# A change to a kernel

A Trainium2 kernel in raw Bass. Each change is traced through the code before it is run; then its result is given, and at the end why.

## The inputs

From the reference program:

~~~python
kernel_name = 'mk_xattn_seq_d1_seqx_r8_237627'
_drawn_inputs = setup_inputs
def setup_inputs(seed: int=0):
    np.random.seed(seed)
    _w = jnp.asarray
    def _rec_inputs():
        import jax
        import jax.numpy as jnp
        _rk = jax.random.key(seed)
        x = -0.0002928 + 1 * jax.random.normal(jax.random.fold_in(_rk, 1), (64, 64, 256), jnp.float32)
        _lenS = 64 - jax.random.randint(jax.random.fold_in(_rk, 7), (64,), 0, max(1, 64 // 4) + 1, jnp.int32)
        _lenS2 = 64 - jax.random.randint(jax.random.fold_in(_rk, 8), (64,), 0, max(1, 64 // 4) + 1, jnp.int32)
        _ctx_2048P = jax.random.normal(jax.random.fold_in(_rk, 11), (64, 16, 256), jnp.float32)
        _ctx_2048c = jax.random.dirichlet(jax.random.fold_in(_rk, 511), 0.3 * jnp.ones((16,), jnp.float32), (64, 64))
        _ctx_2048t = jnp.einsum('bsk,bkd->bsd', _ctx_2048c, _ctx_2048P)
        _ctx_2048t = _ctx_2048t * jax.lax.rsqrt(jnp.mean(jnp.square(_ctx_2048t)) + 1e-12) * 0.953939
        ctx_2048 = -1.39393e-06 + 0.999914 * (_ctx_2048t + 0.3 * jax.random.normal(jax.random.fold_in(_rk, 611), (64, 64, 256), jnp.float32))
        return (x, ctx_2048)
    x, ctx_2048 = _rec_inputs()
    def _L0_xattn_setup():
        import jax, jax.numpy as jnp
        import numpy as np
        N, C, S, S2, H, CTX = (4, 64, 256, 256, 8, 64)
        EPS = 1e-05
        key = jax.random.key(seed)
        ks = jax.random.split(key, 6)
        sd = lambda fan: 1.0 / np.sqrt(fan)
        return {'input': jax.random.normal(ks[0], (N, C, S), jnp.float32), 'context': jax.random.normal(ks[1], (N, CTX, S2), jnp.float32), 'gamma': jnp.ones((C,), jnp.float32), 'beta': jnp.zeros((C,), jnp.float32), 'Wq': jax.random.normal(ks[2], (C * H, C), jnp.float32) * sd(C), 'bq': jnp.zeros((C * H,), jnp.float32), 'Wkv': jax.random.normal(ks[3], (C * H * 2, CTX), jnp.float32) * sd(CTX), 'bkv': jnp.zeros((C * H * 2,), jnp.float32), 'Wo': jax.random.normal(ks[4], (C, C * H), jnp.float32) * sd(C * H), 'bo': jnp.zeros((C,), jnp.float32)}
    _L0_xattn_all = _L0_xattn_setup()
    _L0_xattn_in = {k: v for k, v in _L0_xattn_all.items() if k in ('gamma', 'beta', 'Wq', 'bq', 'Wkv', 'bkv', 'Wo', 'bo')}
    del _L0_xattn_all
    return {'x': x, 'ctx_2048': ctx_2048, 'L0_xattn_gamma': _L0_xattn_in['gamma'], 'L0_xattn_beta': _L0_xattn_in['beta'], 'L0_xattn_Wq': _L0_xattn_in['Wq'], 'L0_xattn_bq': _L0_xattn_in['bq'], 'L0_xattn_Wkv': _L0_xattn_in['Wkv'], 'L0_xattn_bkv': _L0_xattn_in['bkv'], 'L0_xattn_Wo': _L0_xattn_in['Wo'], 'L0_xattn_bo': _L0_xattn_in['bo']}
def setup_inputs(seed=0):
    import zlib
    import numpy as np
    out = dict(_drawn_inputs(seed))
    spreads = {'L0_xattn_gamma': (1.0, 0.2),
     'L0_xattn_beta': (0.0, 0.1),
     'L0_xattn_bq': (0.0, 0.1),
     'L0_xattn_bkv': (0.0, 0.1),
     'L0_xattn_bo': (0.0, 0.1)}
    factors = {}
    for name, (base, spread) in spreads.items():
        noise = np.random.default_rng([zlib.crc32(name.encode()), seed]).standard_normal(out[name].shape)
        drawn = base * np.exp(spread * noise) if base else spread * noise
        out[name] = jnp.asarray(drawn.astype(out[name].dtype))
    for name, factor in factors.items():
        out[name] = (out[name] * factor).astype(out[name].dtype)
    return out
~~~

## The kernel

This version passes the check below. Lines that stand in the diff are not repeated here, as marked.

~~~python
from contextlib import ExitStack
import concourse.bass as bass
from concourse import mybir
F32 = mybir.dt.float32
F32R = mybir.dt.float32r
ALU = mybir.AluOpType
ACT = mybir.ActivationFunctionType
AX = mybir.AxisListType
B, C, S = 64, 64, 256
K, CK = 256, 64
H = 8
EPS = 1e-5
SCALE = float(C) ** -0.5
PS = 2
NPAIR = B // PS
UNITS = PS * H
# ... lines 17 to 55 stand in the diff
    def shift(self, n):
        return Pair(self.j, self.c + n)
    def exists(self):
        return not isinstance(self.j, int) or 0 <= self.c < NPAIR
    def first(self):
        return isinstance(self.j, int) and self.c == 0
    def parity(self):
        return self.c % 2
    def count(self, per_pair, k):
        return self.j * (2 * per_pair) + (per_pair * self.c + k)
    def dma_count(self, k):
        return self.j * 16 + 16 * (self.c // 2 + k)
    def rows(self):
        return self.j * (2 * PS) + PS * self.c
def of_step(pair, item):
    return (pair.shift(item // UNITS), item % UNITS)
def work(pair, order):
    for at, kind, item in in_order(order):
        owner = pair.shift(-int(at // UNITS))
        if owner.exists():
            yield kind, item, owner
def wait(eng, sem, value):
    if not isinstance(value, int) or value > 0:
        eng.wait_ge(sem, value)
def on_both_halves(vector):
    return vector.unsqueeze(0).broadcast_to([2, C])
def walk(eng, steps):
    steps(Pair(0, -1))
    steps(Pair(0, 0))
    with eng.Fori(0, (NPAIR - 2) // 2) as j:
        steps(Pair(j, 1))
        steps(Pair(j, 2))
    steps(Pair(0, NPAIR - 1))
    steps(Pair(0, NPAIR))
def build(nc, x, ctx, gamma, beta, Wq, bq, Wkv, bkv, Wo, bo, out):
    stack = ExitStack()
    with stack:
        def sb(name, shape, dt=F32):
            return stack.enter_context(nc.sbuf_tensor(name, shape, dt))
        def pb(name, shape):
            return stack.enter_context(nc.psum_tensor(name, shape, F32))
        def sem(name):
            return stack.enter_context(nc.semaphore(name))
        wq2 = sb("wq2", [128, HP, 2, C])
        wk = sb("wk", [128, HP, CK])
        wv2 = sb("wv2", [128, HP, 2, CK])
        wo = sb("wo", [C, H * C])
        bq_col = sb("bq_col", [128, HP])
        bv_col = sb("bv_col", [128, HP])
        bo2 = sb("bo2", [128, 1])
        gamma2 = sb("gamma2", [128, 1])
        beta_col = sb("beta_col", [C, 1])
# ... lines 108 to 121 stand in the diff
        minus_half = sb("minus_half", [128, PS])
        x2 = [sb(f"x2_{i}", [128, PS, S]) for i in range(2)]
        c2 = [sb(f"c2_{i}", [128, PS, K]) for i in range(2)]
        x_res = [sb(f"x_res_{i}", [128, S]) for i in range(2)]
        moments = sb("moments", [128, PS, 6])
        mean_var = sb("mean_var", [128, PS, 2])
        mean = sb("mean", [128, PS])
        centred = sb("centred", [128, PS])
        squared = sb("squared", [128, PS])
        spread = sb("spread", [128, PS])
# ... lines 132 to 151 stand in the diff
        qk_loaded = sem("qk_loaded")
        weights_loaded = sem("weights_loaded")
        x_loaded = [sem(f"x_loaded_{i}") for i in range(2)]
        c_loaded = [sem(f"c_loaded_{i}") for i in range(2)]
        x_res_loaded = [sem(f"x_res_loaded_{i}") for i in range(2)]
        y_free = [sem(f"y_free_{i}") for i in range(2)]
        consts_ready = sem("consts_ready")
        w_mm = sem("w_mm")
        w_act = sem("w_act")
        w_dve = sem("w_dve")
        moments_ready = sem("moments_ready")
        mean_var_ready = sem("mean_var_ready")
        mean_summed = sem("mean_summed")
        centred_ready = sem("centred_ready")
        squared_ready = sem("squared_ready")
        spread_ready = sem("spread_ready")
        var_summed = sem("var_summed")
# ... lines 169 to 182 stand in the diff
        recip_ready = sem("recip_ready")
        probs_ready = sem("probs_ready")
        probs_turned = sem("probs_turned")
        probs_t_act = sem("probs_t_act")
        probs_t_dve = sem("probs_t_dve")
        values_summed = sem("values_summed")
        values_ready = sem("values_ready")
        attended = sem("attended")
        y_ready = sem("y_ready")
        ACT_EVACS = [u for u in range(UNITS) if u not in DVE_EVACS]
        def probs_t_wait(eng, pair, unit):
            if unit in DVE_EVACS:
                order = sorted(DVE_EVACS)
                wait(eng, probs_t_dve, pair.count(len(order), order.index(unit) + 1))
            else:
                wait(eng, probs_t_act, pair.count(len(ACT_EVACS), ACT_EVACS.index(unit) + 1))
        qk_weights = [(gamma2[:, :], on_both_halves(gamma))] + [
            (wq2[:, :, i, :], Wq.rearrange("(p r) c -> r p c", r=128)) for i in range(2)]
        out_weights = [(wo[:, :], Wo), (bv_col[:, :], bkv[H * C:2 * H * C].rearrange("(p r) -> r p", r=128)),
                       (bo2[:, :], on_both_halves(bo))]
        k_weights = [(wk[:, :, :], Wkv[0:H * C, :].rearrange("(p r) c -> r p c", r=128))]
        v_weights = [(beta_col[:, :], beta.unsqueeze(1)), (bq_col[:, :], bq.rearrange("(p r) -> r p", r=128))] + [
            (wv2[:, :, i, :], Wkv[H * C:2 * H * C, :].rearrange("(p r) c -> r p c", r=128)) for i in range(2)]
        QK_DMAS = len(qk_weights) + len(k_weights)
        OTHER_DMAS = len(out_weights) + len(v_weights)
        def load_weights(eng, weights, loaded):
            for dst, src in weights:
                eng.dma_start(dst, src, allow_slow_non_contiguous=True).then_inc(loaded, 16)
        block = stack.enter_context(nc.Block())
        @block.sync
        def _(sync):
            def load_x(pair, row):
                p = pair.parity()
                src = x[bass.ds(row, PS), :, :].rearrange("s c q -> c s q")
                for half in range(2):
                    sync.dma_start(x2[p][64 * half:64 * half + 64, :, :], src).then_inc(x_loaded[p], 16)
            def load_c(pair, row):
                p = pair.parity()
                src = ctx[bass.ds(row, PS), :, :].rearrange("s c q -> c s q")
                for half in range(2):
                    sync.dma_start(c2[p][64 * half:64 * half + 64, :, :], src).then_inc(c_loaded[p], 16)
            load_x(Pair(0, 0), 0)
            for p in range(2):
                sync.sem_inc(y_free[p], 16)
            load_weights(sync, k_weights, qk_loaded)
            load_c(Pair(0, 0), 0)
            load_weights(sync, v_weights, weights_loaded)
            load_x(Pair(0, 1), 2)
            load_c(Pair(0, 1), 2)
# ... lines 232 to 266 stand in the diff
                steps(Pair(j, 1))
                steps(Pair(j, 2))
            for c in range(NPAIR - 3, NPAIR + 1):
                steps(Pair(0, c))
            for p in range(2):
                sync.wait_ge(y_free[p], 16 * (NPAIR // 2 + 1))
        @block.tensor
        def _(pe):
            def query_key_products():
# ... lines 276 to 282 stand in the diff
                for p in range(HP):
                    mm = pe.transpose(turned[0][:, C * p:C * p + C], wo[:, 128 * p:128 * p + 128], ident[0:64, 0:64])
                mm.then_inc(w_mm, 1)
                pe.wait_ge(w_act, 3)
                for p in range(HP):
                    pe.matmul(turned[1][:, p:p + 1], qk[0:64, 2 * p:2 * p + 2, :], beta_col[:, :], start=True, stop=True)
                for p in range(HP):
                    for r in (0, 64):
# ... lines 291 to 300 stand in the diff
                                   wv2[r:r + 64, h // 2, :, :], wo_t2[r:r + 64, h // 2, 0, :], start=True, stop=True)
                mm.then_inc(w_mm, 1)
                for p in range(HP):
# ... lines 304 to 345 stand in the diff
                if owner.exists():
                    probs_t_wait(pe, owner, v)
                for kt in range(KT):
                    for qt in range(QT):
# ... lines 350 to 383 stand in the diff
                wait(pe, spread_ready, pair.count(1, 1))
                pe.matmul(misc[:, PS:2 * PS], ones[:, :], spread[:, :], start=True, stop=True
# ... lines 386 to 404 stand in the diff
                        sum_spreads(owner)
            pe.wait_ge(consts_ready, 4)
            walk(pe, steps)
        @block.scalar
        def _(act):
            def query_key_steps():
                act.wait_ge(qk_loaded, 16 * QK_DMAS)
# ... lines 412 to 426 stand in the diff
                    act.copy(u_t[:, i::2, :], turned[i][:, 0:HP * C].rearrange("r (p c) -> r p c", p=HP)
                             ).then_inc(w_act, 1)
            def copy_turned(pair, unit):
# ... lines 430 to 466 stand in the diff
                        copy_turned(owner, item)
                    else:
                        copy_values(owner, item)
            load_weights(act, qk_weights, qk_loaded)
            load_weights(act, out_weights, weights_loaded)
            walk(act, steps)
        @block.vector
        def _(dve):
            def query_key_steps():
# ... lines 476 to 523 stand in the diff
                for s in range(PS):
                    dve.bn_stats(moments[:, s, :], x2[p][:, s, :]).then_inc(moments_ready, 1)
            def channel_mean_var(pair):
                for s in range(PS):
                    dve.bn_aggr(mean_var[:, s, :], moments[:, s, :]).then_inc(mean_var_ready, 1)
            def channel_spread(pair):
                wait(dve, mean_summed, pair.count(1, 1))
                dve.tensor_copy(mean[:, :], misc[:, 0:PS]).then_inc(centred_ready, 1)
                dve.tensor_tensor(centred[:, :], mean_var[:, :, 0], misc[:, 0:PS], ALU.subtract
                                  ).then_inc(centred_ready, 1)
                wait(dve, centred_ready, pair.count(2, 2))
                dve.tensor_tensor(squared[:, :], centred[:, :], centred[:, :], ALU.mult).then_inc(squared_ready, 1)
                wait(dve, squared_ready, pair.count(1, 1))
                dve.tensor_tensor(spread[:, :], squared[:, :], mean_var[:, :, 1], ALU.add).then_inc(spread_ready, 1)
            def sample_variance(pair):
                wait(dve, var_summed, pair.count(1, 1))
                dve.tensor_scalar(variance[:, :], misc[:, PS:2 * PS], EPS, None, ALU.add).then_inc(variance_ready, 1)
# ... lines 541 to 573 stand in the diff
                        row_max(owner, item)
                    elif kind == "recip":
                        reciprocal(owner, item)
                    elif kind == "moments":
                        channel_moments(owner)
                        wait(dve, moments_ready, owner.count(2, 2))
                    elif kind == "mean_var":
                        channel_mean_var(owner)
                    elif kind == "spread":
                        channel_spread(owner)
                    elif kind == "sample_var":
# ... lines 585 to 592 stand in the diff
        @block.gpsimd
        def _(pool):
            pool.memset(ident[:, :], 0.0).then_inc(consts_ready, 1)
            pool.memset(ones[:, :], 1.0 / 128).then_inc(consts_ready, 1)
            pool.memset(minus_half[:, :], -0.5).then_inc(consts_ready, 1)
            pool.wait_ge(consts_ready, 3)
            pool.affine_select(out=ident[:, :], in_=ident[:, :], compare_op=ALU.not_equal, fill=1.0, base=0,
                               pattern=[[-1, 128]], channel_multiplier=1).then_inc(consts_ready, 1)
            def divide(pair, unit):
                wait(pool, recip_ready, pair.count(UNITS, unit + 1))
                p = probs[:, unit % PROBS, :, :]
                pool.tensor_tensor(p, p, recip[:, unit, :].unsqueeze(2).broadcast_to([128, QT, K]), ALU.mult
                                   ).then_inc(probs_ready, 1)
# ... lines 606 to 641 stand in the diff
    import numpy as np
    import concourse.bacc as bacc
    from concourse.bass_utils import run_bass_kernel_spmd
    nc = bacc.Bacc("TRN2", target_bir_lowering=False, num_devices=1)
    arrays, args = {}, []
    for name in _INS:
        a = np.ascontiguousarray(inputs[name])
        arrays[f"in_{name}"] = a
        args.append(nc.dram_tensor(f"in_{name}", a.shape, mybir.dt.from_np(a.dtype), kind="ExternalInput").ap())
    args.append(nc.dram_tensor("out", (B, C, S), F32, kind="ExternalOutput").ap())
    build(nc, *args)
    r = run_bass_kernel_spmd(nc, [arrays], core_ids=[0])
    return r.results[0]["out"]
~~~

## The check

Each version is built for the chip and then run in the instruction-level simulator with its race detector on. The run must end, and the outputs must be finite and agree with the reference within bounds. A version can fail by a data race, a semaphore race, a deadlock, NaN or inf, wrong values, a read of memory that it has not written, or a refusal by the build. The simulator fills memory that was never written with NaN and refuses most reads of bytes that still belong to an earlier tile.

## Change 1, to the kernel above

~~~diff
--- before.py
+++ after.py
@@ -17,39 +17,41 @@
 QT = S // 128
 KT = K // 128
 HP = H // 2
-FILL_BANKS = 4
+FILL_PAIRS = 2
 PT_BANKS = 2
 PROBS = 8
 PROBS_T = 8
 DVE_EVACS = frozenset(range(0, UNITS, 2))
 def every(kind, at, count, distance=1.0):
     return [(at + distance * i, kind, i) for i in range(count)]
-PROJ, VALUES, DISTANCE = -8.57, -4.16, 1.87
-PE_ORDER = (every("scores", -3.69, UNITS) + every("proj", PROJ, HP, 4) + every("turn", 1.26, UNITS)
-            + every("attend", 4.1, H, PS) + every("values", VALUES, PS * KT, DISTANCE)
+STEPS = UNITS // 2
+SCORES, PROJ, VALUES = -4.4, -9.2, -6.3
+PE_ORDER = (every("scores", SCORES, STEPS, 2) + [(PROJ, "proj", 0), (PROJ + 4.9, "proj", 1)] + every("turn", 1.26, UNITS)
+            + every("attend", 6.1, HP, 4) + every("values", VALUES, KT, 4)
             + [(-13.42, "mean", 0), (-11.99, "var", 0)])
-ACT_ORDER = (every("t_hi", PROJ + 0.21, HP, 4) + every("exp", -2.39, UNITS)
+ACT_ORDER = ([(PROJ + 0.4, "t_even", 0), (PROJ + 5.4, "t_even", 1)] + every("exp", -2.39, UNITS)
              + [work for work in every("copy", 1.27, UNITS) if work[2] not in DVE_EVACS]
-             + every("values", VALUES + 0.38, PS * KT, DISTANCE))
-DVE_ORDER = (every("t_lo", PROJ + 1.08, HP, 4) + every("max", -3.24, UNITS) + every("recip", -1.98, UNITS)
+             + [(VALUES + 1.1, "values", 0), (VALUES + 5.0, "values", 1)])
+DVE_ORDER = ([(PROJ + 0.6, "t_odd", 0), (PROJ + 5.6, "t_odd", 1)] + every("max", -3.24, UNITS) + every("recip", -1.98, UNITS)
              + [work for work in every("copy", 0.93, UNITS) if work[2] in DVE_EVACS]
              + [(-15.75, "moments", 0), (-14.01, "mean_var", 0), (-13.2, "spread", 0),
-                (-12.47, "sample_var", 0), (-11.46, "norm", 0), (-7.73, "c_hi", 0), (18.63, "result", 0)])
-POOL_ORDER = every("divide", -1.67, UNITS) + [(-12.79, "root", 0), (-11.54, "x_lo", 0), (-7.21, "c_lo", 0)]
-SYNC_ORDER = (every("t_hi", PROJ + 0.21 + 0.5, HP, 4) + every("t_lo", PROJ + 1.08 + 1.0, HP, 4)
-              + [(-11.46 + 1.0, "load_x", 0), (-7.21 + 2.0, "load_c", 0), (8.5, "residual", 0),
-                 (18.63 + 1.0, "store", 0)])
+                (-12.47, "sample_var", 0), (-11.46, "norm", 0), (20.63, "result", 0)])
+POOL_ORDER = every("divide", -1.67, UNITS) + [(-12.79, "root", 0)]
+SYNC_ORDER = [(-11.46 + 1.0, "load_x", 0), (SCORES + 2 * STEPS - 0.5, "load_c", 0), (10.5, "residual", 0),
+              (20.63 + 1.0, "store", 0)]
 def in_order(order):
     return sorted(order, key=lambda work: work[0] % UNITS)
 _kinds = [_kind for _, _kind, _ in in_order(DVE_ORDER)]
 assert _kinds[(_kinds.index("moments") + 1) % len(_kinds)] != "mean_var"
-FILLS = [(_kind, _item, _at) for _at, _kind, _item in in_order(PE_ORDER) if _kind in ("scores", "proj")]
+FILLS = [(_kind, _item, _at) for _at, _kind, _item in in_order(PE_ORDER) if _kind in ("scores", "proj", "values")]
 NFILL = len(FILLS)
-assert NFILL % FILL_BANKS == 0
+assert NFILL % FILL_PAIRS == 0
 def fill_of(kind, item):
     return [f[:2] for f in FILLS].index((kind, item))
-def bank_of(kind, item):
-    return fill_of(kind, item) % FILL_BANKS
+def banks_of(kind, item):
+    return fill_of(kind, item) % FILL_PAIRS
+def unit_of(head, sample):
+    return 4 * (head // 2) + 2 * sample + head % 2
 class Pair:
     def __init__(self, j, c):
         self.j, self.c = j, c
@@ -108,14 +110,10 @@
         gamma_scaled = sb("gamma_scaled", [128, 1])
         qk = sb("qk", [128, H, CK])
         qk_gamma = sb("qk_gamma", [128, H, CK])
-        w_straight = sb("w_straight", [128, H, CK], F32R)
-        w_crossed = sb("w_crossed", [128, H, CK], F32R)
         d_part = sb("d_part", [128, HP])
         d_col = sb("d_col", [128, HP])
         wo_t2 = sb("wo_t2", [128, HP, 2, C])
         u_t = sb("u_t", [128, H, C])
-        u_straight = sb("u_straight", [128, H, C], F32R)
-        u_crossed = sb("u_crossed", [128, H, C], F32R)
         out_bias = sb("out_bias", [128, 1])
         ident = sb("ident", [128, 128])
         ones = sb("ones", [128, 128])
@@ -132,20 +130,15 @@
         variance = sb("variance", [128, PS])
         rstd = sb("rstd", [128, PS])
         xhat = [sb(f"xhat_{i}", [128, PS, S]) for i in range(2)]
-        x_stack = [sb(f"x_stack_{i}", [128, PS, S], F32R) for i in range(2)]
-        c_straight = [sb(f"c_straight_{i}", [128, PS, K], F32R) for i in range(2)]
-        c_crossed = [sb(f"c_crossed_{i}", [128, PS, K], F32R) for i in range(2)]
         values = [sb(f"values_{i}", [128, PS, KT, H, C]) for i in range(2)]
-        t_up = sb("t_up", [128, HP, PS, S], F32R)
-        t_low = sb("t_low", [128, HP, PS, S], F32R)
-        t_stack = sb("t_stack", [128, H, PS, S], F32R)
+        t = sb("t", [128, HP, PS, S])
         neg_max = sb("neg_max", [128, UNITS, QT])
         denom = sb("denom", [128, UNITS, QT])
         recip = sb("recip", [128, UNITS, QT])
         probs = sb("probs", [128, PROBS, QT, K])
         probs_t = sb("probs_t", [128, PROBS_T, KT, S])
         y = [sb(f"y_{i}", [128, S]) for i in range(2)]
-        fill = [pb(f"fill_{i}", [128, 512]) for i in range(FILL_BANKS)]
+        fill = [pb(f"fill_{i}", [128, 2, 512]) for i in range(FILL_PAIRS)]
         turned = [pb(f"turned_{i}", [128, 512]) for i in range(PT_BANKS)]
         out_bank = pb("out_bank", [128, 512])
         misc = pb("misc", [128, 512])
@@ -169,14 +162,9 @@
         variance_ready = sem("variance_ready")
         rstd_ready = sem("rstd_ready")
         xhat_ready = sem("xhat_ready")
-        x_hi_ready = sem("x_hi_ready")
-        x_stack_ready = sem("x_stack_ready")
-        c_hi_ready = sem("c_hi_ready")
-        c_lo_ready = sem("c_lo_ready")
         projected = sem("projected")
-        t_hi_ready = sem("t_hi_ready")
-        t_lo_ready = sem("t_lo_ready")
-        t_stacked = [sem(f"t_stacked_{i}") for i in range(HP)]
+        t_even_ready = sem("t_even_ready")
+        t_odd_ready = sem("t_odd_ready")
         scored = sem("scored")
         max_ready = sem("max_ready")
         exp_ready = sem("exp_ready")
@@ -232,35 +220,24 @@
             def steps(pair):
                 rows = {}
                 for kind, item, owner in work(pair, SYNC_ORDER):
-                    if kind not in ("t_hi", "t_lo"):
-                        row = (owner.shift(2) if kind.startswith("load") else owner).rows()
-                        rows[kind] = row if isinstance(row, int) else sync.snap(row)
+                    row = (owner.shift(2) if kind.startswith("load") else owner).rows()
+                    rows[kind] = row if isinstance(row, int) else sync.snap(row)
                 for kind, item, owner in work(pair, SYNC_ORDER):
                     p = owner.parity()
                     if kind == "load_x" and owner.shift(2).exists():
                         wait(sync, xhat_ready, owner.count(2, 2))
                         load_x(owner.shift(2), rows[kind])
                     elif kind == "load_c" and owner.shift(2).exists():
-                        wait(sync, c_lo_ready, owner.count(2, 2))
+                        wait(sync, scored, owner.count(STEPS, STEPS))
                         load_c(owner.shift(2), rows[kind])
                     elif kind == "residual":
-                        wait(sync, attended, owner.count(H, 1 - H))
+                        wait(sync, attended, owner.count(HP, 1 - HP))
                         sync.dma_start(x_res[p][:, :], x[bass.ds(rows[kind], PS), :, :].rearrange("s c q -> (s c) q")
                                        ).then_inc(x_res_loaded[p], 16)
                     elif kind == "store":
                         wait(sync, y_ready, owner.count(1, 1))
                         sync.dma_start(out[bass.ds(rows[kind], PS), :, :].rearrange("s c q -> (s c) q"),
                                        y[p][:, :]).then_inc(y_free[p], 16)
-                    elif kind == "t_hi":
-                        wait(sync, t_hi_ready, owner.count(HP, item + 1))
-                        for o in range(2):
-                            sync.dma_start(t_stack[0:64, 2 * item + o, :, :].bitcast(F32),
-                                           t_up[64 * o:64 * o + 64, item, :, :].bitcast(F32)).then_inc(t_stacked[item], 16)
-                    elif kind == "t_lo":
-                        wait(sync, t_lo_ready, owner.count(HP, item + 1))
-                        for o in range(2):
-                            sync.dma_start(t_stack[64:128, 2 * item + o, :, :].bitcast(F32),
-                                           t_low[64 * o:64 * o + 64, item, :, :].bitcast(F32)).then_inc(t_stacked[item], 16)
             for c in (-1, 0):
                 steps(Pair(0, c))
             with sync.Fori(0, (NPAIR - 4) // 2) as j:
@@ -276,7 +253,7 @@
                 pe.wait_ge(qk_loaded, 16 * QK_DMAS)
                 for h in range(H):
                     r = 64 * (h % 2)
-                    mm = pe.matmul(fill[h % 2][:, CK * (h // 2):CK * (h // 2) + CK],
+                    mm = pe.matmul(fill[0][:, h % 2, CK * (h // 2):CK * (h // 2) + CK],
                                    wq2[r:r + 64, h // 2, :, :], wk[r:r + 64, h // 2, :], start=True, stop=True)
                 mm.then_inc(w_mm, 1)
                 pe.wait_ge(weights_loaded, 16 * OTHER_DMAS)
@@ -291,10 +268,10 @@
                         mm = pe.matmul(turned[1][r:r + 64, HP + p:HP + p + 1], wk[r:r + 64, p, :],
                                        bq_col[r:r + 64, p:p + 1], start=True, stop=True)
                 mm.then_inc(w_mm, 1)
-                pe.wait_ge(w_dve, 4)
+                pe.wait_ge(w_dve, 1)
             def output_value_products():
-                pe.wait_ge(w_act, 6)
-                pe.wait_ge(w_dve, 6)
+                pe.wait_ge(w_act, 5)
+                pe.wait_ge(w_dve, 3)
                 for h in range(H):
                     r = 64 * (h % 2)
                     mm = pe.matmul(turned[h % 2][:, C * (h // 2):C * (h // 2) + C],
@@ -304,42 +281,59 @@
                     mm = pe.matmul(out_bank[:, 0:1], wo_t2[:, p, :, :], bv_col[:, p:p + 1],
                                    start=(p == 0), stop=(p == HP - 1))
                 mm.then_inc(w_mm, 1)
-            def free_bank(pair, k):
-                k -= FILL_BANKS
-                if k < 0:
-                    pair, k = pair.shift(-1), k + NFILL
-                kind, item, step = FILLS[k]
-                owner = pair.shift(-int(step // UNITS))
-                if owner.exists():
-                    if kind == "scores":
-                        wait(pe, exp_ready, owner.count(UNITS, item + 1))
-                    else:
-                        wait(pe, t_lo_ready, owner.count(HP, item + 1))
-            def scores(pair, v, bank):
-                h, s, p = v // PS, v % PS, pair.parity()
+            def free_banks(pair, k):
+                for back in range(FILL_PAIRS, NFILL + 1, FILL_PAIRS):
+                    kind, item, step = FILLS[(k - back) % NFILL]
+                    owner = pair.shift(-(back > k) - int(step // UNITS))
+                    if owner.exists():
+                        if kind == "scores":
+                            wait(pe, exp_ready, owner.count(UNITS, 2 * item + 2))
+                        elif kind == "proj":
+                            wait(pe, t_even_ready, owner.count(HP // 2, item + 1))
+                            wait(pe, t_odd_ready, owner.count(HP // 2, item + 1))
+                        else:
+                            wait(pe, values_ready, owner.count(KT, item + 1))
+                        break
+            def scores(pair, step, banks):
+                hp, s, p = step // PS, step % PS, pair.parity()
                 for qt in range(QT):
-                    lhs = t_stack[:, h, s, 128 * qt:128 * qt + 128]
-                    dst = bank[:, K * qt:K * qt + K]
-                    pe.matmul(dst, lhs, c_straight[p][:, s, :], start=True, stop=False)
-                    mm = pe.matmul(dst, lhs, c_crossed[p][:, s, :], start=False, stop=True)
+                    for o in range(2):
+                        r = 64 * o
+                        mm = pe.matmul(banks[:, o, K * qt:K * qt + K], t[r:r + 64, hp, s, 128 * qt:128 * qt + 128],
+                                       c2[p][r:r + 64, s, :], start=True, stop=True)
                 mm.then_inc(scored, 1)
-            def project(pair, hp, bank):
-                xs = x_stack[pair.parity()][:, :, :]
-                pe.matmul(bank[:, :], w_straight[:, 2 * hp:2 * hp + 2, :], xs, start=True, stop=False)
-                pe.matmul(bank[:, :], w_crossed[:, 2 * hp:2 * hp + 2, :], xs, start=False, stop=True).then_inc(projected, 1)
-            def fill_bank(pair, kind, item, owner):
+            def project(pair, i, banks):
+                for o in range(2):
+                    r = 64 * o
+                    hp = 2 * i + o
+                    mm = pe.matmul(banks[:, o, :], qk_gamma[r:r + 64, 2 * hp:2 * hp + 2, :],
+                                   xhat[pair.parity()][r:r + 64, :, :], start=True, stop=True)
+                mm.then_inc(projected, 1)
+            def make_values(pair, kt, banks):
+                for s in range(PS):
+                    r = 64 * s
+                    mm = pe.matmul(banks[:, s, :], c2[pair.parity()][r:r + 64, s, 128 * kt:128 * kt + 128],
+                                   u_t[r:r + 64, :, :], start=True, stop=True)
+                mm.then_inc(values_summed, 1)
+            def fill_banks(pair, kind, item, owner):
                 k = fill_of(kind, item)
-                free_bank(pair, k)
+                free_banks(pair, k)
+                banks = fill[k % FILL_PAIRS]
                 if kind == "scores":
+                    if item % (2 * PS) == 0:
+                        wait(pe, t_even_ready, owner.count(HP // 2, item // (2 * PS) + 1))
+                        wait(pe, t_odd_ready, owner.count(HP // 2, item // (2 * PS) + 1))
+                    scores(owner, item, banks)
+                elif kind == "proj":
                     if item == 0:
-                        wait(pe, c_lo_ready, owner.count(2, 2))
-                    if item % (2 * PS) == 0:
-                        wait(pe, t_stacked[item // (2 * PS)], owner.count(64, 64))
-                    scores(owner, item, fill[k % FILL_BANKS])
+                        wait(pe, xhat_ready, owner.count(2, 2))
+                    project(owner, item, banks)
                 else:
                     if item == 0:
-                        wait(pe, x_stack_ready, owner.count(1, 1))
-                    project(owner, item, fill[k % FILL_BANKS])
+                        wait(pe, c_loaded[owner.parity()], owner.dma_count(1) * 2)
+                        if owner.first():
+                            pe.wait_ge(w_act, 7)
+                    make_values(owner, item, banks)
             def turn_probs(pair, unit):
                 wait(pe, probs_ready, pair.count(UNITS, unit + 1))
                 owner, v = of_step(pair, unit - PT_BANKS)
@@ -350,34 +344,22 @@
                         mm = pe.transpose(turned[unit % PT_BANKS][:, S * kt + 128 * qt:S * kt + 128 * qt + 128],
                                           probs[:, unit % PROBS, qt, 128 * kt:128 * kt + 128], ident[:, :])
                 mm.then_inc(probs_turned, 1)
-            def attend(pair, h):
-                units = [PS * h + s for s in range(PS)]
-                for unit in units:
+            def attend(pair, hp):
+                for unit in range(4 * hp, 4 * hp + 4):
                     probs_t_wait(pe, pair, unit)
-                if h == 0:
-                    wait(pe, values_ready, pair.count(PS * KT, PS * KT))
+                if hp == 0:
+                    wait(pe, values_ready, pair.count(KT, KT))
                     wait(pe, y_ready, pair.count(1, 0))
-                for kt in range(KT):
-                    for s in range(PS):
-                        mm = pe.matmul(out_bank[64 * s:64 * s + 64, 0:S], values[pair.parity()][:, s, kt, h, :],
-                                       probs_t[:, units[s] % PROBS_T, kt, :],
-                                       start=(h == 0 and kt == 0), stop=(h == H - 1 and kt == KT - 1))
+                for h in (2 * hp, 2 * hp + 1):
+                    for kt in range(KT):
+                        for s in range(PS):
+                            mm = pe.matmul(out_bank[64 * s:64 * s + 64, 0:S], values[pair.parity()][:, s, kt, h, :],
+                                           probs_t[:, unit_of(h, s) % PROBS_T, kt, :],
+                                           start=(h == 0 and kt == 0), stop=(h == H - 1 and kt == KT - 1))
                 mm.then_inc(attended, 1)
-            def make_values(pair, i):
-                s, kt = i // KT, i % KT
-                if i == 0:
-                    wait(pe, c_lo_ready, pair.count(2, 2))
-                    wait(pe, variance_ready, pair.count(1, 1))
-                    if pair.first():
-                        pe.wait_ge(w_dve, W_DVE)
-                else:
-                    wait(pe, values_ready, pair.count(PS * KT, i))
-                lhs = c_straight[pair.parity()][:, s, 128 * kt:128 * kt + 128]
-                pe.matmul(misc[:, :], lhs, u_straight[:, :, :], start=True, stop=False)
-                pe.matmul(misc[:, :], lhs, u_crossed[:, :, :], start=False, stop=True).then_inc(values_summed, 1)
             def sum_means(pair):
                 wait(pe, mean_var_ready, pair.count(2, 2))
-                wait(pe, values_ready, pair.count(PS * KT, 0))
+                wait(pe, variance_ready, pair.count(1, 0))
                 pe.matmul(misc[:, 0:PS], ones[:, :], mean_var[:, :, 0], start=True, stop=True
                           ).then_inc(mean_summed, 1)
             def sum_spreads(pair):
@@ -386,19 +368,17 @@
                           ).then_inc(var_summed, 1)
             def steps(pair):
                 for kind, item, owner in work(pair, PE_ORDER):
-                    if kind == "proj" and owner.first():
-                        if item == 0:
+                    if owner.first() and item == 0:
+                        if kind == "proj":
                             query_key_products()
-                        elif item == 1:
+                        elif kind == "values":
                             output_value_products()
-                    if kind in ("scores", "proj"):
-                        fill_bank(pair, kind, item, owner)
+                    if kind in ("scores", "proj", "values"):
+                        fill_banks(pair, kind, item, owner)
                     elif kind == "turn":
                         turn_probs(owner, item)
                     elif kind == "attend":
                         attend(owner, item)
-                    elif kind == "values":
-                        make_values(owner, item)
                     elif kind == "mean":
                         sum_means(owner)
                     else:
@@ -412,15 +392,13 @@
                 act.mul(gamma_scaled[:, :], gamma2[:, :], SCALE).then_inc(w_act, 1)
                 act.wait_ge(w_mm, 1)
                 for i in range(2):
-                    act.copy(qk[:, i::2, :], fill[i][:, 0:HP * CK].rearrange("r (p c) -> r p c", p=HP)
+                    act.copy(qk[:, i::2, :], fill[0][:, i, 0:HP * CK].rearrange("r (p c) -> r p c", p=HP)
                              ).then_inc(w_act, 1)
-                act.wait_ge(w_dve, 1)
-                act.copy(w_crossed[:, :, :], qk_gamma[:, :, :]).then_inc(w_act, 1)
                 act.wait_ge(w_mm, 2)
                 for i in range(2):
                     act.copy(wo_t2[:, :, i, :], turned[0][:, 0:HP * C].rearrange("r (p c) -> r p c", p=HP)
                              ).then_inc(w_act, 1)
-                act.wait_ge(w_dve, 6)
+                act.wait_ge(w_dve, 3)
             def output_value_steps():
                 act.wait_ge(w_mm, 4)
                 for i in range(2):
@@ -430,37 +408,38 @@
                 wait(act, probs_turned, pair.count(UNITS, unit + 1))
                 owner, older = of_step(pair, unit - PROBS_T)
                 if owner.exists():
-                    wait(act, attended, owner.count(H, older // PS + 1))
+                    wait(act, attended, owner.count(HP, older // (2 * PS) + 1))
                 act.copy(probs_t[:, unit % PROBS_T, :, :], turned[unit % PT_BANKS][:, :]
                          ).then_inc(probs_t_act, 1)
             def exponentials(pair, unit):
-                bank = fill[bank_of("scores", unit)]
+                bank = fill[banks_of("scores", unit // 2)][:, unit % 2, :]
                 wait(act, max_ready, pair.count(UNITS, unit + 1))
                 wait(act, probs_turned, pair.count(UNITS, unit + 1 - PROBS))
                 for qt in range(QT):
                     ins = act.activation(probs[:, unit % PROBS, qt, :], bank[:, K * qt:K * qt + K], ACT.Exp,
                                          bias=neg_max[:, unit, qt:qt + 1], accum_out=denom[:, unit, qt:qt + 1])
                 ins.then_inc(exp_ready, 1)
-            def t_hi(pair, hp):
-                wait(act, projected, pair.count(HP, hp + 1))
+            def t_even(pair, i):
+                wait(act, projected, pair.count(HP // 2, i + 1))
                 if pair.shift(-1).exists():
-                    wait(act, scored, pair.shift(-1).count(UNITS, 2 * PS * (hp + 1)))
-                act.activation(t_up[:, hp, :, :], fill[bank_of("proj", hp)][:, :], ACT.Identity,
-                               bias=d_col[:, hp:hp + 1]).then_inc(t_hi_ready, 1)
-            def copy_values(pair, i):
-                wait(act, values_summed, pair.count(PS * KT, i + 1))
-                if i == 0:
-                    wait(act, attended, pair.count(H, -H))
-                act.copy(values[pair.parity()][:, i // KT, i % KT, :, :], misc[:, :]).then_inc(values_ready, 1)
+                    wait(act, scored, pair.shift(-1).count(STEPS, 2 * PS * (i + 1)))
+                act.activation(t[:, 2 * i, :, :], fill[banks_of("proj", i)][:, 0, :], ACT.Identity,
+                               bias=d_col[:, 2 * i:2 * i + 1]).then_inc(t_even_ready, 1)
+            def copy_values(pair, kt):
+                wait(act, values_summed, pair.count(KT, kt + 1))
+                if kt == 0:
+                    wait(act, attended, pair.count(HP, -HP))
+                act.copy(values[pair.parity()][:, :, kt, :, :], fill[banks_of("values", kt)][:, :, :]
+                         ).then_inc(values_ready, 1)
             def steps(pair):
                 for kind, item, owner in work(pair, ACT_ORDER):
-                    if kind == "t_hi" and owner.first():
-                        if item == 0:
+                    if owner.first() and item == 0:
+                        if kind == "t_even":
                             query_key_steps()
-                        elif item == 1:
+                        elif kind == "values":
                             output_value_steps()
-                    if kind == "t_hi":
-                        t_hi(owner, item)
+                    if kind == "t_even":
+                        t_even(owner, item)
                     elif kind == "exp":
                         exponentials(owner, item)
                     elif kind == "copy":
@@ -476,48 +455,36 @@
                 dve.wait_ge(w_act, 3)
                 dve.tensor_scalar(qk_gamma[:, :, :], qk[:, :, :], gamma_scaled[:, 0:1], None, ALU.mult
                                   ).then_inc(w_dve, 1)
-                dve.wait_ge(w_dve, 1)
-                dve.tensor_copy(w_straight[:, :, :], qk_gamma[:, :, :]).then_inc(w_dve, 1)
-                dve.wait_ge(w_dve, 2)
-                dve.wait_ge(w_act, 4)
-                for w, r in ((w_straight, 64), (w_crossed, 0)):
-                    dve.tensor_tensor(w[r:r + 64, :, :], qk_gamma[r:r + 64, :, :], w[r:r + 64, :, :].bitcast(F32),
-                                      ALU.subtract).then_inc(w_dve, 1)
                 dve.wait_ge(w_mm, 3)
                 dve.tensor_scalar(d_part[:, :], turned[1][:, 0:HP], SCALE, None, ALU.mult).then_inc(w_dve, 1)
-                dve.wait_ge(w_dve, 5)
+                dve.wait_ge(w_dve, 2)
                 dve.scalar_tensor_tensor(out=d_col[:, :], in0=turned[1][:, HP:2 * HP], scalar=SCALE, in1=d_part[:, :],
                                          op0=ALU.mult, op1=ALU.add).then_inc(w_dve, 1)
+                dve.wait_ge(w_dve, 3)
             def output_value_steps():
-                dve.wait_ge(w_act, 8)
-                dve.tensor_copy(u_straight[:, :, :], u_t[:, :, :]).then_inc(w_dve, 1)
-                dve.tensor_copy(u_crossed[:, :, :], u_t[:, :, :]).then_inc(w_dve, 1)
-                dve.wait_ge(w_dve, 8)
-                for u, r in ((u_straight, 64), (u_crossed, 0)):
-                    dve.tensor_tensor(u[r:r + 64, :, :], u_t[r:r + 64, :, :], u[r:r + 64, :, :].bitcast(F32),
-                                      ALU.subtract).then_inc(w_dve, 1)
                 dve.wait_ge(w_mm, 5)
                 dve.tensor_tensor(out_bias[:, :], out_bank[:, 0:1], bo2[:, :], ALU.add).then_inc(w_dve, 1)
             def copy_turned(pair, unit):
                 wait(dve, probs_turned, pair.count(UNITS, unit + 1))
                 owner, older = of_step(pair, unit - PROBS_T)
                 if owner.exists():
-                    wait(dve, attended, owner.count(H, older // PS + 1))
+                    wait(dve, attended, owner.count(HP, older // (2 * PS) + 1))
                 dve.tensor_copy(probs_t[:, unit % PROBS_T, :, :], turned[unit % PT_BANKS][:, :]
                                 ).then_inc(probs_t_dve, 1)
             def row_max(pair, unit):
-                wait(dve, scored, pair.count(UNITS, unit + 1))
+                wait(dve, scored, pair.count(STEPS, unit // 2 + 1))
                 dve.tensor_reduce(neg_max[:, unit, :],
-                                  fill[bank_of("scores", unit)][:, :].rearrange("p (t k) -> p t k", t=QT),
+                                  fill[banks_of("scores", unit // 2)][:, unit % 2, :].rearrange("p (t k) -> p t k", t=QT),
                                   AX.X, ALU.max, negate=True).then_inc(max_ready, 1)
             def reciprocal(pair, unit):
                 wait(dve, exp_ready, pair.count(UNITS, unit + 1))
                 dve.reciprocal(recip[:, unit, :], denom[:, unit, :]).then_inc(recip_ready, 1)
-            def t_lo(pair, hp):
-                wait(dve, t_hi_ready, pair.count(HP, hp + 1))
-                dve.scalar_tensor_tensor(out=t_low[:, hp, :, :], in0=fill[bank_of("proj", hp)][:, :], scalar=d_col[:, hp:hp + 1],
-                                         in1=t_up[:, hp, :, :].bitcast(F32), op0=ALU.add, op1=ALU.subtract
-                                         ).then_inc(t_lo_ready, 1)
+            def t_odd(pair, i):
+                wait(dve, projected, pair.count(HP // 2, i + 1))
+                if pair.shift(-1).exists():
+                    wait(dve, scored, pair.shift(-1).count(STEPS, 2 * PS * (i + 1)))
+                dve.tensor_scalar(t[:, 2 * i + 1, :, :], fill[banks_of("proj", i)][:, 1, :], d_col[:, 2 * i + 1:2 * i + 2],
+                                  None, ALU.add).then_inc(t_odd_ready, 1)
             def channel_moments(pair):
                 p = pair.parity()
                 wait(dve, x_loaded[p], pair.dma_count(1) * 2)
@@ -541,33 +508,28 @@
             def normalise(pair):
                 wait(dve, rstd_ready, pair.count(1, 1))
                 if not isinstance(pair.j, int) or pair.c > 1:
-                    wait(dve, projected, pair.count(HP, -HP))
+                    wait(dve, projected, pair.count(HP // 2, -(HP // 2)))
                 for s in range(PS):
                     dve.tensor_scalar(xhat[pair.parity()][:, s, :], x2[pair.parity()][:, s, :], mean[:, s:s + 1], rstd[:, s:s + 1],
                                       ALU.subtract, ALU.mult).then_inc(xhat_ready, 1)
-                wait(dve, xhat_ready, pair.count(2, 2))
-                dve.tensor_copy(x_stack[pair.parity()][:, :, :], xhat[pair.parity()][:, :, :]).then_inc(x_hi_ready, 1)
-            def context_hi(pair):
-                p = pair.parity()
-                wait(dve, c_loaded[p], pair.dma_count(1) * 2)
-                dve.tensor_copy(c_straight[p][0:64, :, :], c2[p][0:64, :, :]).then_inc(c_hi_ready, 1)
-                dve.tensor_copy(c_crossed[p][64:128, :, :], c2[p][64:128, :, :]).then_inc(c_hi_ready, 1)
             def result(pair):
                 p = pair.parity()
-                wait(dve, attended, pair.count(H, H))
+                wait(dve, attended, pair.count(HP, HP))
+                if pair.first():
+                    dve.wait_ge(w_dve, 4)
                 wait(dve, x_res_loaded[p], pair.dma_count(1))
                 wait(dve, y_free[p], pair.dma_count(1))
                 dve.scalar_tensor_tensor(out=y[p][:, :], in0=out_bank[:, 0:S], scalar=out_bias[:, 0:1], in1=x_res[p][:, :],
                                          op0=ALU.add, op1=ALU.add).then_inc(y_ready, 1)
             def steps(pair):
                 for kind, item, owner in work(pair, DVE_ORDER):
-                    if kind == "t_lo" and owner.first():
+                    if kind == "t_odd" and owner.first():
                         if item == 0:
                             query_key_steps()
                         elif item == 1:
                             output_value_steps()
-                    if kind == "t_lo":
-                        t_lo(owner, item)
+                    if kind == "t_odd":
+                        t_odd(owner, item)
                     elif kind == "copy":
                         copy_turned(owner, item)
                     elif kind == "max":
@@ -585,8 +547,6 @@
                         sample_variance(owner)
                     elif kind == "norm":
                         normalise(owner)
-                    elif kind == "c_hi":
-                        context_hi(owner)
                     else:
                         result(owner)
             walk(dve, steps)
@@ -606,36 +566,13 @@
             def inverse_root(pair):
                 wait(pool, variance_ready, pair.count(1, 1))
                 pool.tensor_tensor(rstd[:, :], variance[:, :], minus_half[:, :], ALU.pow).then_inc(rstd_ready, 1)
-            def x_lo(pair):
-                wait(pool, x_hi_ready, pair.count(1, 1))
-                half = x_stack[pair.parity()][64:128, :, :]
-                pool.tensor_tensor(half, xhat[pair.parity()][64:128, :, :], half.bitcast(F32), ALU.subtract).then_inc(x_stack_ready, 1)
-            def context_lo(pair):
-                p = pair.parity()
-                wait(pool, c_hi_ready, pair.count(2, 2))
-                pool.tensor_tensor(c_straight[p][64:128, :, :], c2[p][64:128, :, :],
-                                   c_crossed[p][64:128, :, :].bitcast(F32), ALU.subtract).then_inc(c_lo_ready, 1)
-                wait(pool, c_lo_ready, pair.count(2, 1))
-                pool.tensor_tensor(c_crossed[p][0:64, :, :], c2[p][0:64, :, :],
-                                   c_straight[p][0:64, :, :].bitcast(F32), ALU.subtract).then_inc(c_lo_ready, 1)
             def steps(pair):
-                done = None
                 for kind, item, owner in work(pair, POOL_ORDER):
-                    if kind in ("x_lo", "c_lo") and done:
-                        wait(pool, probs_ready, done[0].count(UNITS, done[1] + 1))
                     if kind == "divide":
                         divide(owner, item)
-                        done = owner, item
-                    elif kind == "root":
+                    else:
                         inverse_root(owner)
-                    elif kind == "x_lo":
-                        x_lo(owner)
-                        wait(pool, x_stack_ready, owner.count(1, 1))
-                    else:
-                        context_lo(owner)
-                        wait(pool, c_lo_ready, owner.count(2, 2))
             walk(pool, steps)
-W_DVE = 11
 _INS = ["x", "ctx_2048", "L0_xattn_gamma", "L0_xattn_beta", "L0_xattn_Wq", "L0_xattn_bq", "L0_xattn_Wkv",
         "L0_xattn_bkv", "L0_xattn_Wo", "L0_xattn_bo"]
 def kernel(**inputs):
~~~

### Trace

**Step 1. The diff, hunk by hunk.**
- Schedule tables: `FILL_BANKS = 4` becomes `FILL_PAIRS = 2`. Scores become 8 steps, proj 2, values 2 and attend 4. `free_banks` later uses the new `FILLS`.
- SBUF: the F32R stacks go and one `t` arrives. PSUM `fill` is two [128, 2, 512] tensors.
- Semaphores: `t_even_ready` and `t_odd_ready` replace the hi, lo and stack ones.
- Sync: t copies are removed, and `load_c` waits on `scored`.
- PE: setup writes `fill[0]`; `free_banks`, `scores`, `project`, `make_values` and `attend` are new.
- ACT and DVE: `w_act` and `w_dve` are renumbered; evacuations of t and values change; `c_hi` goes.
- Pool: `x_lo` and `c_lo` go.

**Step 2. Space and operands.** Each `fill` tensor is 4 KiB per partition, two banks. Two of them make 4 banks; `turned` has 2, and `out_bank` and `misc` one each: 8 of 8. SBUF shrinks. Each fp32 matmul output is at most 512 columns in one bank. `copy_values` reads two banks at once; the Trainium skill (Advanced Engine Details and Errata) says one instruction may read several PSUM banks.

**Step 3. Do different row tiles share a bank?** In `scores` and `project`, rows 64*o go to `banks[:, o, ...]`. In `make_values`, rows 64*s go to `banks[:, s, :]`. Setup writes `fill[0][:, h % 2, ...]` with r = 64*(h % 2). Each row tile has its own `fill` bank.

**Step 4. Index meaning.** Score step 2*hp+s, half o is unit 4*hp+2*s+o, which equals `unit_of(2*hp+o, s)`. `project` item i writes hp 2i to half 0 and 2i+1 to half 1, matching `t_even` and `t_odd`. x2, c2, `qk` and `u_t` hold both halves, so rows r:r+64 are valid. The arithmetic agrees.

**Step 5. Setup counters.** `w_act`: gamma_scaled 1, qk 2 and 3, wo_t2 4 and 5, u_t 6 and 7. `w_dve`: qk_gamma 1, d_part 2, d_col 3, out_bias 4. PE waits `w_dve` 1 before projecting, which implies `w_act` 3, so `fill[0]` has been read. `make_values` waits `w_act` 7 for u_t. `result` waits `w_dve` 4.
Could attend 0 overwrite `out_bank[:, 0:1]` before out_bias reads it, now that the `W_DVE` wait is gone? Attend 0 waits `probs_t_dve` for units 0 and 2, incremented by later instructions on DVE's strict FIFO. Closed.

**Step 6. Fill order.** Positions modulo 16, sorted:
k0 1.6 scores3; k1 3.6 scores4; k2 5.6 scores5; k3 6.8 proj0; k4 7.6 scores6; k5 9.6 scores7; k6 9.7 values0; k7 11.6 scores0; k8 11.7 proj1; k9 13.6 scores1; k10 13.7 values1; k11 15.6 scores2.
NFILL is 12, so the assertion holds. The slot is k % 2: scores0, scores1 and scores2 (k7, k9, k11) all use `fill[1]`; values0, proj1 and values1 use `fill[0]`. Entries with negative raw time belong to pair c+1.

**Step 7. Prologue, pair -1.** Only pair 0's work exists. proj0 in `fill[1]` needs no wait; values0 in `fill[0]` none. scores0 skips the missing scores7 and waits proj0's evacuations. proj1 waits `values_ready` 1. scores1 waits `exp_ready` 2. ACT order is t_even0 (7.2), values0 (10.8), t_even1 (12.2), exp0 (13.61), exp1 (14.61), values1 (14.7), exp2 (15.61), with no copies, since owner -1 does not exist. scores1 is released by exp1, and scores2 by exp3 at 0.61 of the next iteration, where copy 15 of owner -1 is skipped. This iteration proceeds.

**Step 8. Iteration 0: can scores1 of pair 1 ever start?** PE near the end runs turn 11 at 12.26, turn 12 at 13.26, scores1 at 13.6, values1 at 13.7, attend 2 at 14.1, turn 13 at 14.26. For scores1, k = 9 and back = 2 gives k = 7, scores0 of pair 1, which exists. The line is `wait(pe, exp_ready, owner.count(UNITS, 2 * item + 2))`, value 16*1 + 2 = 18. That is exp unit 1 of pair 1.
On ACT, exp 0 stands at 13.61 and exp 1 at 14.61. Odd units are copied on ACT, because `DVE_EVACS` holds the evens; copy 13 stands at 1.27 + 13 = 14.27, between them. Its owner is pair 0, which exists. It does `wait(act, probs_turned, pair.count(UNITS, unit + 1))`, value 14, meaning turn 13 of pair 0.
Turn 13 lies on PE after scores1. So scores1 waits for exp 1, exp 1 stands behind copy 13, copy 13 waits for turn 13, and turn 13 stands behind scores1.

**Step 9. Does anything break that cycle?** `exp_ready` is incremented only by `ins.then_inc(exp_ready, 1)`, once per unit, so 18 needs unit 1. `probs_turned` is incremented only in `turn_probs`, once per unit in PE order. ACT's queue is strict FIFO (the Trainium skill, TensorE). On TensorE only LDWEIGHTS can be pulled ahead; matmuls and transposes stay in program order. `in_order` sorts solely by time modulo 16, so neither stream can be permuted. DVE is no way out, since unit 13 is odd. The cycle is closed.

**Step 10. Is it a single place?** scores2 (15.6) waits exp 3 at 0.61, behind copy 15 at 0.27, which needs turn 15 at 0.26, behind scores2. The same shape would stop there too.

**Step 11. Anything met earlier?** c2 is read after values0 waits `c_loaded` for both loads; `load_c` waits all 8 steps of `scored`. xhat reuse waits `projected` at 2c-2, all of pair c-2. t reuse waits 4*(i+1) score steps of the previous pair. values reuse waits `attended` 4c-4. probs_t reuse waits attend older//4. misc is protected by `variance_ready`. No race shows in the printed lines up to iteration 0.

**Step 12. Weighing.** The data layout and counters look sound. The closed wait cycle between PE and ACT is independent of timing and falls in the first iteration with a live pair, before any output is stored. The forecast is a deadlock.

Verdict before the run: it deadlocks (chance of passing: 4 in 100).

### Result

The version deadlocked.

~~~text
DeadlockException: Deadlock detected!
simulate(): machine quiescent with 30 timeline(s) still parked — deadlock:
  core 0 I-1276: parked on SemWait { wait: SyncWait { sync_type: semaphore, id: 132, ant_name: Some("probs_turned"), wait_mode: sem_ge_imm, wait_value: Some(8), wait_reg: None }, receive_overhead_ns: 8 }
  core 0 I-1840: parked on SemWait { wait: SyncWait { sync_type: semaphore, id: 127, ant_name: Some("scored"), wait_mode: sem_ge_imm, wait_value: Some(7), wait_reg: None }, receive_overhead_ns: 7 }
  core 0 I-2389: parked on SemWait { wait: SyncWait { sync_type: semaphore, id: 130, ant_name: Some("recip_ready"), wait_mode: sem_ge_imm, wait_value: Some(12), wait_reg: None }, receive_overhead_ns: 35 }
[cut]
~~~

## Trying a fix

Steps 8 and 10 found this cycle; the run meets it earlier, at scores6 of pair 0. `probs_turned` 8 is copy 7, ahead of exp 11; `scored` 7 is max 12; `recip_ready` 12 is divide 11. A repair must put scores6 after turn 7. PE's line is cut.

~~~diff
--- before.py
+++ after.py
@@ -26,5 +26,5 @@
     return [(at + distance * i, kind, i) for i in range(count)]
 STEPS = UNITS // 2
-SCORES, PROJ, VALUES = -4.4, -9.2, -6.3
+SCORES, PROJ, VALUES = -3.3, -9.2, -6.3
 PE_ORDER = (every("scores", SCORES, STEPS, 2) + [(PROJ, "proj", 0), (PROJ + 4.9, "proj", 1)] + every("turn", 1.26, UNITS)
             + every("attend", 6.1, HP, 4) + every("values", VALUES, KT, 4)
~~~

Each odd exp now stands 1.91 after its score step, so the next step, 2 later, follows it and the copy and turn before it. The sorted fills become scores2 to scores5, proj0, scores6, values0, scores7, proj1, scores0, values1, scores1; every reuse follows its evacuation. NFILL stays 12. proj0 now reuses the setup bank `fill[0]`, covered by `w_dve` 1. The margin is small but order is fixed; unseen races remain the risk. Chance of passing: 85 in 100.

The patched version passed the check.

The check passes, so the reordering cures the deadlock; the version was not run on a chip. It adds no wait. "A repair must put scores6 after turn 7" is too strong: moving exp 11 ahead of copy 7 on ACT would break that cycle too. The patch gives up earlier score steps and, through `SCORES`, sets `load_c` at 12.2 instead of 11.1. The nearest score reuse keeps 0.09 of schedule time.

## Why change 1 failed

A fill may wait only for work that does not stand, on another in-order stream, behind a wait for something that this stream issues later. This follows from the code and the Trainium skill on engine queues: ACT is strict FIFO and TensorE keeps matmul order, so a chip would hang too (not run). Before, four one-unit banks protected these lines: a score waited for the exponential three units older, scheduled 1.7 before it, or a projection's evacuation.

The trace in hindsight. The mechanism was right, but steps 8 and 10 trace later cycles of that shape, not the one that stopped the run. Step 8 decided it with score step 1 of pair 1 at 13.6; that cycle is real, but PE already stops at 7.6, on score step 6 of pair 0. The traced cycle would need `probs_turned` 14.

Step 10 is true but incomplete: it asks "Is it a single place?" and adds only scores2; score step 6 has the same shape and comes first. Two more places that the trace missed share it: `values` 0 at 9.7 (exponential 13, copy 9, turn 9 at 10.26) and score step 0 of pair 1 at 11.6 (exponential 15, copy 11, turn 11 at 12.26). Step 11 asks "Anything met earlier?" and answers only for reuse and races; for wait cycles the answer was yes, at score step 6.

In the patched version `values` 0 stays at 9.7, but the fill before it in its slot is now proj0, so it waits for `t_even` and `t_odd` instead. Score step 0 moves to 12.7, step 1 to 14.7, after turn 13 at 14.26, and step 2 to 0.7, after turn 15 at 0.26, where it waits for `values` 1 instead of exponential 3. The first run left the race checks of step 11 untested beyond the stop; the patched version passed them.

To carry over. When a change alters which earlier work a buffer's refill waits for, check for every refill that this work does not stand, on another in-order stream, behind a wait for something that the refilling stream issues later, directly or through further streams. Begin with the earliest refill; here that meant the exponential on ACT, the copy ahead of it and the turn that PE issues after the fill.
